# A change to a kernel

A Trainium2 kernel in raw Bass. Each change is traced through the code before it is run; then its result is given, and at the end why.

## The inputs

From the reference program:

~~~python
kernel_name = 'mk_seq_postln_d1_jaxref_r8_2f11e6'
_drawn_inputs = setup_inputs
def setup_inputs(seed: int=0):
    np.random.seed(seed)
    _w = jnp.asarray
    def _L0_attn_setup():
        import jax, jax.numpy as jnp
        import numpy as np
        EMBED = 128
        WIN = 128
        NUM_HEADS = 16
        HQ = 16
        HKV = 4
        HEAD_DIM = EMBED // NUM_HEADS
        G = HQ // HKV
        key = jax.random.key(seed)
        k = jax.random.split(key, 5)
        B, S = (1, 256)
        x = jax.random.normal(k[0], (B, S, EMBED), dtype=jnp.float32)
        Wq = jax.random.normal(k[1], (HQ * HEAD_DIM, EMBED), dtype=jnp.float32) * 0.02
        Wk = jax.random.normal(k[2], (HKV * HEAD_DIM, EMBED), dtype=jnp.float32) * 0.02
        Wv = jax.random.normal(k[3], (HKV * HEAD_DIM, EMBED), dtype=jnp.float32) * 0.02
        Wo = jax.random.normal(k[4], (EMBED, HQ * HEAD_DIM), dtype=jnp.float32) * 0.02
        return {'x': x, 'Wq': Wq, 'Wk': Wk, 'Wv': Wv, 'Wo': Wo}
    _L0_attn_in = _L0_attn_setup()
    def _L0_ffn_setup():
        import jax, jax.numpy as jnp
        import numpy as np
        TOP_K = 2
        key = jax.random.key(seed)
        ks = jax.random.split(key, 5)
        B, T, D, E, F = (2, 256, 128, 8, 256)
        scale_d = 1.0 / np.sqrt(D)
        scale_f = 1.0 / np.sqrt(F)
        return {'x': jax.random.normal(ks[0], (B, T, D), jnp.float32), 'kernel_router_DE': jax.random.normal(ks[1], (D, E), jnp.float32) * scale_d, 'kernel_gating_EDF': jax.random.normal(ks[2], (E, D, F), jnp.float32) * scale_d, 'kernel_up_EDF': jax.random.normal(ks[3], (E, D, F), jnp.float32) * scale_d, 'kernel_down_EFD': jax.random.normal(ks[4], (E, F, D), jnp.float32) * scale_f}
    _L0_ffn_in = _L0_ffn_setup()
    _d = {'L0_attn_x': _L0_attn_in['x'], 'L0_attn_Wq': _L0_attn_in['Wq'], 'L0_attn_Wk': _L0_attn_in['Wk'], 'L0_attn_Wv': _L0_attn_in['Wv'], 'L0_attn_Wo': _L0_attn_in['Wo'], 'L0_ffn_kernel_router_DE': _L0_ffn_in['kernel_router_DE'], 'L0_ffn_kernel_gating_EDF': _L0_ffn_in['kernel_gating_EDF'], 'L0_ffn_kernel_up_EDF': _L0_ffn_in['kernel_up_EDF'], 'L0_ffn_kernel_down_EFD': _L0_ffn_in['kernel_down_EFD']}
    _x0 = _d['L0_attn_x']
    _d['L0_attn_x'] = jax.random.normal(jax.random.fold_in(jax.random.key(seed), 1), (2, 2048, 128), dtype=_x0.dtype)
    del _x0
    return _d
def setup_inputs(seed=0):
    import zlib
    import numpy as np
    out = dict(_drawn_inputs(seed))
    spreads = {}
    factors = {'L0_attn_Wq': 8.0, 'L0_attn_Wk': 8.0, 'L0_attn_Wv': 2.886}
    for name, (base, spread) in spreads.items():
        noise = np.random.default_rng([zlib.crc32(name.encode()), seed]).standard_normal(out[name].shape)
        drawn = base * np.exp(spread * noise) if base else spread * noise
        out[name] = jnp.asarray(drawn.astype(out[name].dtype))
    for name, factor in factors.items():
        out[name] = (out[name] * factor).astype(out[name].dtype)
    return out
~~~

## The kernel

This version passes the check below. Parts that the changes do not touch are left out, as marked.

~~~python
from contextlib import ExitStack
import numpy as np
import concourse.bass as bass
from concourse import mybir
F32 = mybir.dt.float32
F32R = mybir.dt.float32r
BF16 = mybir.dt.bfloat16
I32 = mybir.dt.int32
ALU = mybir.AluOpType
ACT = mybir.ActivationFunctionType
AX = mybir.AxisListType
P = 128
D = 128
SEQ = 2048
NB = 2
TOK = NB * SEQ
NT = TOK // P
TPS = SEQ // P
KV, G, HD = 4, 4, 8
NR, NV = 2, 2
GT = 4 * P
NGR = TOK // GT
TC = G * P
E, F = 8, 256
FH = F // P
NH = E * FH
SCALE = 1.0 / float(np.sqrt(np.float32(HD)))
BIG = 1e30
EPS = 1e-5
RSQRT_SEED = 0x5F3759DF
KA, KB = 48, 50
RING = 8
RT_OPS = 21
RT_TILES = 8
SL_OPS = 8
TB_OPS = 19
TB_ROWS = 13
PARTS = [(0, 16), (16, 24), (24, 32)]
NPH = len(PARTS)
CAP = SEQ + P
NJ = SEQ // P
SLOTS = 40
BLOCKS = [2 * (b - a) + E for a, b in PARTS]
UNIT = [(ph, i) for ph in range(NPH) for i in range(BLOCKS[ph] // 2)]
EW = 5 * F
ROWS = E * CAP + E * P
NU = len(UNIT)
LAST_UNIT = [max(k for k in range(NU) if UNIT[k][0] == ph) for ph in range(NPH)]
XIN, YOUT, YIN = 6, 8, 16
SETS = [(0, TPS)] + [(t, t + 4) for t in range(TPS, NT, 4)]
CB_TILE, CB_SET = 4, 12
def combined_before(t):
    return CB_TILE * t + CB_SET * sum(b <= t for a, b in SETS)
def set_of(t):
    return next(i for i, (a, b) in enumerate(SETS) if a <= t < b)
def part_of(t):
    return next(ph for ph, (a, b) in enumerate(PARTS) if a <= t < b)
def groups(ph):
    return PARTS[ph][0] // RT_TILES, PARTS[ph][1] // RT_TILES
C_ID = 0
C_REV = C_ID + P
C_ADD = C_REV + E
C_DREP = C_ADD + 32
C_SEL = C_DREP + 32
C_VSEL = C_SEL + 2
C_BLK = C_VSEL + 2
C_ROW = C_BLK + 16
C_LO = C_ROW + 2
C_RUN = C_LO + 2
C_J = C_RUN + E
C_LE = C_J + NJ
C_I = C_LE + E * E
C_IROW = C_I + SLOTS
C_F32_END = C_IROW + SLOTS
C_ONEQ = C_F32_END
C_AL = C_ONEQ + P
C_AR = C_AL + 32
C_ONEK = C_AR + 32
C_BL = C_ONEK + P
C_BR = C_BL + 64
C_BEFORE = C_BR + 64
C_ALL = C_BEFORE + P
C_END = C_ALL + P
M_ONEQ, M_AL, M_AR, M_ONEK, M_BL, M_BR, M_BEFORE, M_ALL, M_END = (
    c - C_ONEQ for c in (C_ONEQ, C_AL, C_AR, C_ONEK, C_BL, C_BR, C_BEFORE, C_ALL, C_END))
FIRST = -2
def first_of_batch(t):
    return t % TPS == 0
def last_of_batch(t):
    return t % TPS == TPS - 1
def a_items(t):
    return [0, 1, 2, 3] + ([] if last_of_batch(t) else [4])
def b_items(t):
    return [i for i in range(5) if not (i == 0 and first_of_batch(t)) and not (i == 3 and last_of_batch(t))]
ITEMS = []
# ... lines 96 to 100 left out
AT = {it: n for n, it in enumerate(ITEMS)}
COUNT = {}
# ... lines 103 to 105 left out
N_A = sum(it[0] == "A" for it in ITEMS)
N_B = len(ITEMS) - N_A
def b_done(t):
    return COUNT["B", t, b_items(t)[-1]]
def rounds(t):
    full = [i for i in b_items(t) if i < 4]
    halves = ([] if first_of_batch(t) else [(4, 0)]) + ([] if last_of_batch(t) else [(4, 1)])
    pieces = [(i, None) for i in full] + halves
    if len(full) == 3:
        pieces = [(full[0], None), (full[1], None), (full[2], None), halves[0]]
    return [pieces[n:n + 2] for n in range(0, len(pieces), 2)]
ROUND_AT = {}
# ... lines 118 to 120 left out
ITEM_ROUND = {}
# ... lines 122 to 125 left out
B_LIST = [it for it in ITEMS if it[0] == "B"]
def ln_group(s):
    m = (s - 5) // 4
    return m if (s - 5) % 4 == 0 and 0 <= m < NGR else None
def x_tile(s):
    t = s - 6
    return t if 0 <= t < NT else None
def lg_group(s):
    m = (s - 10) // 4
    return m if (s - 10) % 4 == 0 and 0 <= m < NGR else None
RT_AT, RANK_AT, SLOT_AT = {}, {}, {}
for m_ in range(NT // RT_TILES):
    s_ = 8 * m_ + 15
    if m_ < NT // RT_TILES - 2:
        RT_AT.update({s_: (m_, (0, 2), (2, 4), (4, 6)), s_ + 1: (m_, (6, 11), (11, 12), (12, 13)),
                      s_ + 2: (m_, (13, 18), (18, 20), (20, 21))})
        RANK_AT[s_ + 2] = m_
        SLOT_AT[s_ + 3] = m_
    else:
        last_ = m_ == NT // RT_TILES - 1
        RT_AT.update({s_: (m_, (0, 2), (2, 2), (2, 2)), s_ + 1: (m_, (2, 7), (7, 7), (7, 7)),
                      s_ + 2: (m_, (7, 12), (12, 12), (12, 12)), s_ + 3: (m_, (12, 18), (18, 18), (18, 18)),
                      s_ + 4: (m_, (18, 21), (21, 21), (21, 21))} if last_ else
                     {s_: (m_, (0, 2), (2, 9), (9, 18)), s_ + 1: (m_, (18, 18), (18, 21), (21, 21))})
        RANK_AT[s_ + 1 + 3 * last_] = m_
        SLOT_AT[s_ + 2 + 3 * last_] = m_
EXP_AT = {s_: (e[0], 0) for s_, e in RT_AT.items() if e[1][0] == 0}
EXP_AT.update({s_ - (e[1][0] == 18 and e[0] == NT // RT_TILES - 1): (e[0], 1) for s_, e in RT_AT.items()
               if any(a_ <= 18 < b_ for a_, b_ in e[1:])})
def projected(s):
    for n in range(1, NGR):
        for what, at in (("q", max(4 * n - 7, FIRST)), ("k", 4 * n - 5), ("v", 4 * n - 4)):
            if s == at:
                return n, what
    return None
TAIL_END = NT + 13
SMALL, STEP_OF = {}, {}
for s_ in range(FIRST, TAIL_END):
    if 0 <= s_ + 1 < NT:
        SMALL["nm", s_ + 1] = len(SMALL) + 1
    if x_tile(s_) is not None:
        SMALL["x1T", x_tile(s_)] = len(SMALL) + 1
    if projected(s_) is not None:
        SMALL[projected(s_)[::-1]] = len(SMALL) + 1
    if lg_group(s_) is not None:
        SMALL["lg", lg_group(s_)] = len(SMALL) + 1
    if s_ in RANK_AT:
        SMALL["rk", RANK_AT[s_]] = len(SMALL) + 1
    for key_ in SMALL:
        STEP_OF.setdefault(key_, s_)
def k_ready(n):
    return 5 * n + 4
def attention_moe(nc, x, xT, wq, wk, wv, wo, wr, wgu, wd, consts, out, q_scr, xs, ys):
    with ExitStack() as ctx:
        def sb(name, shape, dt=F32):
            return ctx.enter_context(nc.sbuf_tensor(name, shape, dt))
        def sem(name):
            return ctx.enter_context(nc.semaphore(name))
        cst = sb("cst", [P, C_F32_END])
# ... lines 185 to 187 left out
        mask = sb("mask", [P, M_END], BF16)
# ... lines 189 to 210 left out
        rden = sb("rden", [P, P])
        attT = sb("attT", [P, P])
        st6 = sb("st6", [P, 4, 6])
        mv = sb("mv", [P, 2, 4, 2])
        nw = sb("nw", [P, 2, 3, 4])
        mv2 = sb("mv2", [P, NT, 2])
        nw2 = sb("nw2", [P, 3, NT])
        x1T = sb("x1T", [P, 8 * P])
        lgs = sb("lgs", [P, NT, E])
        rt = sb("rt", [P, 8, RT_TILES, E])
        rs = sb("rs", [P, 9, RT_TILES])
        msk = sb("msk", [P, RT_TILES, E], BF16)
        rk = sb("rk", [P, RT_TILES + 1, E])
        run = sb("run", [P, NPH, E])
        choice = sb("choice", [P, NT, 2, E])
        wts = sb("wts", [P, NT, 2])
        place = sb("place", [P, NT, 2])
        slot = sb("slot", [P, NT, 2], I32)
        ends = sb("ends", [P, NPH, E], I32)
        none = sb("none", [P, D])
        ge = sb("ge", [P, SLOTS, E])
        tb = sb("tb", [P, SLOTS, E])
        tv = sb("tv", [P, 5, E])
        ti = sb("ti", [P, 3, SLOTS])
        tab = sb("tab", [P, NPH, 2, SLOTS], I32)
# ... lines 236 to 247 left out
        pX = [ctx.enter_context(nc.psum_tensor(f"pX{i}", [P, 2, 512], F32)) for i in range(3)]
        pV = ctx.enter_context(nc.psum_tensor("pV", [P, 512], F32))
        pM = ctx.enter_context(nc.psum_tensor("pM", [P, 512], F32))
# ... lines 251 to 263 left out
        m_psum = sem("m_psum")
        m_evac = sem("m_evac")
# ... lines 266 to 290 left out
        rt_ops = sem("rt_ops")
        rt_exp = sem("rt_exp")
        s_none = sem("s_none")
        sl_ops = sem("sl_ops")
# ... lines 295 to 313 left out
        def wait(eng, s, n):
            if n > 0:
                eng.wait_ge(s, n)
        def pair(item):
            return pX[AT[item] % 3]
        def wait_pair(eng, item):
            n = AT[item] - 3
            if n >= 0:
                old = ITEMS[n]
                eng.wait_ge(a_max if old[0] == "A" else exp_done, COUNT[old])
        def tile(t):
            return xr[:, t, :]
        def rows_done(eng, ph):
            last = LAST_UNIT[ph] + 1
            for j in range(YOUT):
                wait(eng, s_ys[j], 16 * len(range(j, last, YOUT)))
        def rows_combined(eng, t):
            eng.wait_ge(cb_ops, combined_before(t) + 2)
        def write_queries(eng, n, j):
            for g in range(G):
                eng.dma_start(q_scr[n % 2][j].rearrange("a p c g t -> (a p) c g t")[:, :, g, :],
                              (qh, ql)[j][32 * g:32 * g + 32, :].bitcast(F32).rearrange("p (c t) -> p c t", t=32)
                              ).then_inc(q_out, 16)
        def read_queries(eng, n, j):
            for pr in range(NR):
                row = 64 * pr + 16 * j
                eng.dma_start(q[row:row + 16, n % 2].bitcast(F32).rearrange("p s c -> p (s c)"),
                              q_scr[n % 2][(0, 1, 0)[j], pr].rearrange("p c g t -> p (c g t)")).then_inc(q_in, 16)
        NORMS = 12
        TABLE_0 = {27: (0, 5), 30: (5, 13), 31: (13, TB_OPS)}
        ZEROS_AT = (10, 22)
        TABLE_AT = (4, 18)
        COMBINE_AT = []
        for t in range(NT):
            COMBINE_AT.append(max([LAST_UNIT[part_of(t)] + 6] + [n + 1 for n in COMBINE_AT[-1:]]))
        MOE_STEPS = {k: NT + i for i, k in enumerate((0, 1, 3, 4, 5, 6, 7, 8, 9, 10, 11, 12, 13))}
        block = ctx.enter_context(nc.Block())
        @block.sync
        def _(sp):
            xg = xT.rearrange("d (n t) -> d n t", t=2 * GT)
            sp.dma_start(xt[:, 0, :], xg[:, 0, :]).then_inc(xt_in, 16)
            sp.dma_start(wq_sb[:], wq).then_inc(s_wq, 16)
            sp.dma_start(wk_sb[:], wk).then_inc(s_wk, 16)
            sp.dma_start(cst[:], consts[:, 0:C_F32_END]).then_inc(s_cst, 16)
            sp.dma_start(wv_sb[:], wv).then_inc(s_wv, 16)
            sp.wait_ge(xt_in, 16)
            sp.dma_start(xt[:, 1, :], xg[:, 1, :]).then_inc(xt_in, 16)
            def queries_out(n):
                wait(sp, q_in, 96 * n)
                for j in range(2):
                    sp.wait_ge(q_split, 2 * n + j + 1)
                    write_queries(sp, n, j)
            def queries_in(n):
                sp.wait_ge(q_out, 128 * (n + 1))
                if n >= 2:
                    sp.wait_ge(b_psum, b_done(4 * (n - 2) + 3))
                for j in range(3):
                    read_queries(sp, n, j)
            def rows_at(places, most):
                return nc.values_load_multi_w_load_instructions(
                    places, engines=[mybir.EngineType.SP], min_val=0, max_val=most,
                    skip_runtime_bounds_check_because="counts of at most 2048 tokens an expert, made on the chip")[1]
            def zeros_last(ph):
                sp.wait_ge(s_none, 1)
                sp.dma_start(xs[ph][E * CAP:, :].rearrange("(j p) c -> p j c", p=P),
                             none[:].rearrange("p (o c) -> p o c", o=1).broadcast_to([P, E, D])).then_inc(s_fill[ph], 16)
            def zeros_behind(ph, first, last):
                if first == 0:
                    sp.wait_ge(sl_ops, groups(ph)[1] * SL_OPS)
                for row in rows_at(ends[0:1, ph, first:last], E * CAP - P):
                    sp.dma_start(xs[ph][bass.ds(row, P), :], none[:]).then_inc(s_fill[ph], 16)
            def step(s):
                if 0 <= s + 1 < NT:
                    a = s + 1
                    sp.wait_ge(m_evac, SMALL["nm", a])
                    wait(sp, nm_in, 64 * a)
                    for v in range(KV):
# ... lines 391 to 394 left out
                for n in range(1, NGR):
# ... lines 396 to 399 left out
                    if s == 4 * n - 4 and n + 1 < NGR:
                        sp.wait_ge(m_evac, SMALL["v", n])
                        sp.wait_ge(xt_in, 16 * (n + 1))
                        sp.dma_start(xt[:, (n + 1) % 2, :], xg[:, n + 1, :]).then_inc(xt_in, 16)
# ... lines 404 to 423 left out
            def rows_in(k):
                ph, i = UNIT[k]
                if i == 0:
                    sp.wait_ge(tb_ops, ph * TB_OPS + TB_ROWS)
                    sp.wait_ge(s_xs[ph], 32 * (PARTS[ph][1] - PARTS[ph][0]))
                    sp.wait_ge(s_fill[ph], 16 * (E + 1))
                if k == 0:
                    sp.wait_ge(m_evac, SMALL["v", NGR - 1])
                if k >= XIN:
                    sp.wait_ge(t_psum, k - XIN + 1)
                for h, row in enumerate(rows_at(tab[0:1, ph, 0, 2 * i:2 * i + 2], ROWS - P)):
                    sp.dma_start(xin[:, k % XIN, h], xs[ph][bass.ds(row, P), :]).then_inc(s_xin[k % XIN], 16)
            def results_out(b, g):
                t = 16 * b + 4 * g
                sp.wait_ge(n2_done, t + 4)
                sp.dma_start(out.rearrange("(t p) d -> p t d", p=P)[:, t:t + 4, :], xr[:, t:t + 4, :]).then_inc(s_out, 16)
            for k in range(NU):
                for ph in range(1, NPH):
                    e = 2 * (k - ZEROS_AT[ph - 1])
                    if 0 <= e < E:
                        zeros_behind(ph, e, e + 2)
                rows_in(k)
            for b in range(NB):
                for g in range(4):
                    results_out(b, g)
            sp.wait_ge(s_out, 16 * NGR)
        @block.gpsimd
        def _(pool):
            pool.memset(nmz[:].bitcast(F32), 0.0).then_inc(s_zero, 1)
            pool.memset(vx[:], 0.0).then_inc(s_zero, 1)
            pool.memset(none[:], 0.0).then_inc(s_none, 1)
            def spread_keys(n, v):
                c0 = (16 * n) % (SEQ // 32)
                return pool.tensor_scalar(kx[:, c0:c0 + 16, v, :], kh[:].bitcast(F32).rearrange("p (c k) -> p c k", k=32),
                                          cst[:, C_ROW + v:C_ROW + v + 1], cst[:, C_SEL + v:C_SEL + v + 1],
                                          ALU.mult, ALU.add)
            def spread_values(n):
                if n >= 4:
                    t = min(4 * (n - 4) + 4, TPS - 1)
                    pool.wait_ge(pv_done, ROUND_AT[t, len(rounds(t)) - 1])
                c0 = (8 * n) % (SEQ // 64)
                pool.tensor_tensor(
                    vx[:, c0:c0 + 8, :, 0:16], vs[:].rearrange("p c (a e) -> p c a e", a=NR),
                    cst[:, C_BLK:C_BLK + 16].rearrange("p (c a e) -> p c a e", c=1, a=1).broadcast_to([P, 8, NR, 16]),
                    ALU.mult).then_inc(v_done, 1)
            def project(n, what):
                if what == "k":
                    done = k_ready(n - 1)
                    pool.wait_ge(m_evac, SMALL["k", n])
                    pool.wait_ge(k_ops, done)
                    pool.tensor_copy(kh[:], ks[:]).then_inc(k_ops, 1)
# ... lines 475 to 483 left out
                if what == "q":
                    pool.wait_ge(m_evac, SMALL["q", n])
                    pool.wait_ge(q_out, 128 * n)
                    pool.tensor_copy(qh[:], qs[:]).then_inc(q_split, 1)
                    pool.wait_ge(q_split, 2 * n + 1)
                    pool.tensor_tensor(ql[:], qs[:], qh[:].bitcast(F32), ALU.subtract).then_inc(q_split, 1)
                if what == "v":
                    pool.wait_ge(m_evac, SMALL["v", n])
                    spread_values(n)
            pool.wait_ge(s_cst, 16)
# ... lines 494 to 498 left out
            def norm(m):
                a, y, h = (nw[:, m % 2, i, :] for i in range(3))
                pool.wait_ge(ln_seed, 2 * m + 2)
                for n in range(NORMS):
# ... lines 503 to 507 left out
                    elif n % 4 == 2:
                        op = pool.tensor_scalar(h, h, -0.5, 1.5, ALU.mult, ALU.add)
                    else:
                        op = pool.tensor_tensor(y, y, h, ALU.mult)
                    op.then_inc(ln_ops, 1)
                pool.wait_ge(ln_ops, m * NORMS + NORMS)
                for i in range(4):
                    pool.tensor_scalar(tile(4 * m + i), tile(4 * m + i), mv[:, m % 2, i, 0:1], y[:, i:i + 1],
                                       ALU.subtract, ALU.mult).then_inc(x1_done, 1)
            def split_weights(c):
                rows = raw[:].rearrange("p (e f) -> p e f", e=2)
                hi, lo = (we_parts[:, 2 * c:2 * c + 2, i * 2 * F:(i + 1) * 2 * F] for i in range(2))
                pool.wait_ge(s_raw, 16 * c + 16)
                pool.tensor_copy(hi, rows).then_inc(s_split, 1)
                pool.wait_ge(s_split, 2 * c + 1)
                pool.tensor_tensor(lo, rows, hi.bitcast(F32), ALU.subtract).then_inc(s_split, 1)
            def sort_rows(t):
                ph, m = part_of(t), t // RT_TILES
                if t % RT_TILES == 0:
                    pool.wait_ge(sl_ops, (m + 1) * SL_OPS)
                pool.wait_ge(x1_done, t + 1)
                for k in range(2):
                    pool.indirect_dma_start(xs[ph][:, :], bass.IndirectOffsetOnAxis(ap=slot[:, t, k:k + 1], axis=0),
                                            tile(t), None, bounds_check=ROWS - 1,
                                            oob_is_err=False).then_inc(s_xs[ph], 16)
            def rows_back(t):
                ph = part_of(t)
                if t == PARTS[ph][0]:
                    pool.wait_ge(tb_ops, (ph + 1) * TB_OPS)
                    rows_done(pool, ph)
                if t >= YIN:
                    rows_combined(pool, t - YIN)
                for k in range(2):
                    pool.indirect_dma_start(yin[:, t % YIN, k, :], None, ys[ph][:, :],
                                            bass.IndirectOffsetOnAxis(ap=source[:, t, k:k + 1], axis=0),
                                            bounds_check=BLOCKS[ph] * P - 1, oob_is_err=False).then_inc(s_yin[t % YIN], 16)
            def step(s):
                if projected(s) is not None:
                    project(*projected(s))
                if s == 28:
# ... lines 548 to 571 left out
        def _(pe):
            def q_cols(t, rows, pr, a, b):
                return q[64 * pr:64 * pr + rows, (t // 4) % 2, t % 4, a * P:b * P]
            def k_cols(rows, pr, a, b):
                return kx[64 * pr:64 * pr + rows, a:b].rearrange("p c v k -> p (c v k)")
            def mask_rows(pr, a, b):
                return mask[64 * pr:64 * pr + 64, a:b]
# ... lines 579 to 610 left out
            def scores_b(t, i):
# ... lines 612 to 616 left out
                wait_pair(pe, item)
                def triangle(pr, a, b, cols):
                    return pe.matmul(bank[:, pr, a * P:b * P].rearrange("p (c g t) -> p c g t", g=G, t=32),
                                     mask_rows(pr, M_ONEK, M_ONEK + P),
                                     mask_rows(pr, cols, cols + 32 * (b - a)).rearrange(
                                         "p (c o t) -> p c o t", o=1, t=32).broadcast_to([64, b - a, G, 32]),
                                     start=False, stop=True, skip_group_check=True)
# ... lines 624 to 664 left out
            def maxima(a):
                pe.wait_ge(nm_done, a + 1)
                return pe.matmul(pM[:, 0:P], nmz[:, a % 2, :], identr[:], start=True, stop=True,
                                 skip_group_check=True)
            def sums(t):
                pe.wait_ge(oT_done, t + 1)
                for at, cols in ((0, C_ADD), (P, C_DREP)):
                    for g in range(G):
                        mm = pe.matmul(pV[32 * g:32 * g + 32, at:at + P], cst[:, cols:cols + 32],
                                       po[:].rearrange("p (c g t) -> p c g t", c=4, g=G)[:, :, g, :], start=at == 0, stop=True, skip_group_check=True)
                mm.then_inc(nd_psum, 1)
            def output(t):
                pe.wait_ge(att_done, t + 1)
                pe.matmul(pM[:, 256:384], attT[:], wo_sb[:], start=True, stop=True,
                          skip_group_check=True).then_inc(y_psum, 1)
            def turn(t):
                pe.wait_ge(x1_done, t + 1)
                return pe.transpose(pM[:, P:2 * P], tile(t), ident)
            def logits(m):
                pe.wait_ge(m_evac, SMALL["x1T", 4 * m + 3])
                for t in range(4 * m, 4 * m + 4):
                    mm = pe.matmul(pM[:, (t % 4) * E:(t % 4 + 1) * E], x1T[:, t % 8 * P:(t % 8 + 1) * P], wr_sb[:],
                                   start=t % 4 == 0, stop=True, skip_group_check=True)
                mm.then_inc(m_psum, 1)
            def ranks(m):
                pe.wait_ge(rt_ops, m * RT_OPS + 17)
                cols = pM[:, 0:(RT_TILES + 1) * E].rearrange("p (t e) -> p t e", e=E)
                pe.matmul(cols[:, 0:RT_TILES], mask[:, M_BEFORE:M_BEFORE + P], msk[:], start=True, stop=True,
                          skip_group_check=True)
                for t in range(RT_TILES):
                    n = RT_TILES - t
                    mm = pe.matmul(cols[:, t + 1:], mask[:, M_ALL:M_ALL + P],
                                   msk[:, t:t + 1, :].broadcast_to([P, n, E]), start=False, stop=True,
                                   skip_group_check=True)
                mm.then_inc(m_psum, 1)
            def tokens(n):
                return xt[:, n % 2, :].rearrange("p (c o k) -> p c o k", o=2, k=32)[:, :, 0, :]
            def values_of(bank, n):
                for c in range(8):
                    mm = pe.matmul(bank[:, c * 32:(c + 1) * 32], xt[:, n % 2, c * P:(c + 1) * P], wv_sb[:],
                                   start=c == 0, stop=True, skip_group_check=True)
                return mm
            def project(n, what):
                pe.wait_ge(xt_in, 16 * (n + 1))
                if what == "k":
                    mm = pe.matmul(pM[:], wk_sb[:], tokens(n), start=True, stop=True, skip_group_check=True)
                elif what == "q":
                    mm = pe.matmul(pM[:], wq_sb[:], tokens(n), start=True, stop=True, skip_group_check=True)
                else:
                    mm = values_of(pM, n)
                mm.then_inc(m_psum, 1)
            def a_item(t, i):
                if 0 <= t < NT and i in a_items(t):
                    scores_a(t, i)
            def b_item(t, i):
                if 0 <= t < NT and i in b_items(t):
                    scores_b(t, i)
            def has(t):
                return 0 <= t < NT
            def step(s):
# ... lines 725 to 733 left out
                if has(s + 1) or x_tile(s) is not None:
                    wait(pe, z_done, min(s - 1, NT))
                    at = SMALL["nm", s + 1] if has(s + 1) else SMALL["x1T", x_tile(s)]
                    wait(pe, m_evac, at - 1)
                if has(s + 1):
                    mm = maxima(s + 1)
                if x_tile(s) is not None:
                    mm = turn(x_tile(s))
                if has(s + 1) or x_tile(s) is not None:
                    mm.then_inc(m_psum, int(has(s + 1)) + int(x_tile(s) is not None))
                a_item(s + 2, 1)
                b_item(s, 1)
# ... lines 746 to 750 left out
                if projected(s) is not None:
                    wait(pe, m_evac, SMALL[projected(s)[::-1]] - 1)
                    project(*projected(s))
                if lg_group(s) is not None:
                    pe.wait_ge(m_evac, SMALL["lg", lg_group(s)] - 1)
                    logits(lg_group(s))
                if s in RANK_AT:
                    wait(pe, z_done, min(s - 1, NT))
                    pe.wait_ge(m_evac, SMALL["rk", RANK_AT[s]] - 1)
                    ranks(RANK_AT[s])
                b_item(s, 2)
# ... lines 762 to 765 left out
                if has(s - 1):
                    wait(pe, m_evac, max((SMALL[key] for key in SMALL if STEP_OF[key] <= s), default=0))
                    output(s - 1)
                if has(s):
                    values(s, 0)
            pe.wait_ge(xt_in, 16)
            pe.wait_ge(s_wq, 16)
            pe.matmul(pX[0][:, 0, :], wq_sb[:], tokens(0), start=True, stop=True, skip_group_check=True).then_inc(p0_psum, 1)
            pe.wait_ge(s_wk, 16)
            pe.matmul(pX[0][:, 1, :], wk_sb[:], tokens(0), start=True, stop=True, skip_group_check=True).then_inc(p0_psum, 1)
            pe.wait_ge(s_wv, 16)
            values_of(pX[1][:, 0, :], 0).then_inc(p0_psum, 1)
# ... lines 778 to 787 left out
            def turn_rows(k):
                pe.wait_ge(s_xin[k % XIN], 32 * (k // XIN + 1))
                wait(pe, xl_done, k)
                for h in range(2):
                    mm = pe.transpose(pX[2][:, 0, h * P:(h + 1) * P], xin[:, k % XIN, h, :], ident)
                mm.then_inc(t_psum, 1)
# ... lines 794 to 811 left out
            def turn_hidden(k):
                pe.wait_ge(h_done, k + 1)
                wait(pe, hT_done, k)
                if k == 0:
                    pe.wait_ge(att_done, NT)
                for i in range(2 * FH):
                    mm = pe.transpose(pV[:, i * P:(i + 1) * P], hid[:, k % 2, i * P:(i + 1) * P], ident)
                mm.then_inc(hT_psum, 1)
            def down(k):
                pe.wait_ge(hT_done, k + 1)
                wait(pe, y_done, k)
                for h in range(2):
                    for f in range(FH):
                        at = (FH * h + f) * P
                        mm = pe.matmul(pX[2][:, 1, h * D:(h + 1) * D], hidT[:, k % 2, at:at + P],
                                       we[:].bitcast(F32)[:, bass.ds(expert[k, h] + 4 * F + f * D, D)], start=at == 0,
                                       stop=True, skip_group_check=True)
                mm.then_inc(d_psum, 1)
# ... lines 830 to 844 left out
        def _(act):
# ... lines 846 to 858 left out
            act.activation(kx[:, 0:16, 0, :], kh[:].bitcast(F32).rearrange("p (c k) -> p c k", k=32), ACT.Identity,
                           bias=cst[:, C_SEL:C_SEL + 1], scale=cst[:, C_ROW:C_ROW + 1]).then_inc(k_ops, 1)
            act.copy(identr[:], ident).then_inc(s_const, 1)
            act.wait_ge(s_zero, 2)
            for v in range(NV):
                act.activation(vx[:, :, :, 16 + v], ident[:, 0:64].rearrange("p (c r) -> p c r", r=NR), ACT.Identity,
                               bias=cst[:, C_VSEL + v:C_VSEL + v + 1], scale=0.0).then_inc(s_const, 1)
            act.wait_ge(s_mask, 16)
            act.copy(mask[:], mraw[:]).then_inc(s_const, 1)
            act.wait_ge(q_out, 128)
            read_queries(act, 0, 1)
            def project(n, what):
                act.wait_ge(m_psum, SMALL[what, n])
                if what == "k":
                    act.wait_ge(k_ops, k_ready(n - 1))
                    act.activation(ks[:], pM[:], ACT.Copy).then_inc(m_evac, 1)
                elif what == "q":
                    act.wait_ge(q_split, 2 * n)
                    act.activation(qs[:], pM[:], ACT.Copy, scale=SCALE).then_inc(m_evac, 1)
                else:
                    act.wait_ge(v_done, n)
                    act.activation(vs[:].rearrange("p c e -> p (c e)"), pM[:, 0:256], ACT.Copy).then_inc(m_evac, 1)
            def exps(t, i):
                if not (0 <= t < NT and i in b_items(t)):
                    return
                item = ("B", t, i)
                n = COUNT[item]
                act.wait_ge(b_psum, n)
                if n > RING:
                    old = B_LIST[n - 1 - RING]
                    act.wait_ge(pv_done, ITEM_ROUND[old[1], old[2]])
                dst = probs[:, (n - 1) % RING]
                src = pair(item)
                if i == 4 and (first_of_batch(t) or last_of_batch(t)):
                    cols = slice(256, 512) if first_of_batch(t) else slice(0, 256)
                    act.activation(dst[:, :, cols], src[:, :, cols], ACT.Exp).then_inc(exp_done, 1)
                else:
                    act.activation(dst, src[:], ACT.Exp).then_inc(exp_done, 1)
            def step(s):
                exps(s, 0)
                if 0 <= s - 1 < NT:
                    act.wait_ge(pv_done, ROUND_AT[s - 1, len(rounds(s - 1)) - 1])
                    wait(act, nd_psum, s - 1)
                    act.copy(po[:], pV[:]).then_inc(oT_done, 1)
                if 0 <= s + 1 < NT:
                    a = s + 1
                    act.wait_ge(m_psum, SMALL["x1T", x_tile(s)] if x_tile(s) is not None else SMALL["nm", a])
                    wait(act, nm_in, 64 * (a - 1))
                    act.activation(stage[:, a % 2, :], pM[0:4 * KV, 0:P], ACT.Copy).then_inc(m_evac, 1)
                t = x_tile(s)
                if t is not None:
                    act.wait_ge(m_psum, SMALL["x1T", t])
                    act.copy(x1T[:, t % 8 * P:(t % 8 + 1) * P], pM[:, P:2 * P]).then_inc(m_evac, 1)
                exps(s, 1)
                if projected(s) is not None:
                    project(*projected(s))
                m = lg_group(s)
                if m is not None:
                    act.wait_ge(m_psum, SMALL["lg", m])
                    act.copy(lgs[:, 4 * m:4 * m + 4, :], pM[:, 0:4 * E].rearrange("p (t e) -> p t e", e=E)).then_inc(m_evac, 1)
                m = RANK_AT.get(s)
                if m is not None:
                    act.wait_ge(m_psum, SMALL["rk", m])
                    wait(act, sl_ops, m * SL_OPS)
                    act.copy(rk[:], pM[:, 0:(RT_TILES + 1) * E].rearrange("p (t e) -> p t e", e=E)).then_inc(m_evac, 1)
                exps(s, 2)
                exps(s, 3)
                if s <= NT:
                    routing_exps(s)
                exps(s, 4)
            def routing_exps(s):
                if s in EXP_AT:
                    m, second = EXP_AT[s]
                    if not second:
                        act.wait_ge(rt_ops, m * RT_OPS + 2)
                        act.activation(rt[:, 1], rt[:, 0], ACT.Exp).then_inc(rt_exp, 1)
                    else:
                        act.wait_ge(rt_ops, m * RT_OPS + 18)
                        act.activation(rs[:, 7, :], rs[:, 6, :], ACT.Exp).then_inc(rt_exp, 1)
            for s in range(FIRST, NT):
                step(s)
            act.wait_ge(pv_done, ROUND_AT[NT - 1, 0])
            def round_rows(k):
                act.wait_ge(t_psum, k + 1)
                wait(act, g_psum, k - 1)
                if k == 0:
                    act.wait_ge(q_out, 128 * NGR)
                act.copy(xh[:, k % 2, :], pX[2][:, 0, 0:2 * P]).then_inc(xh_done, 1)
            def silu(k):
                if k == 0:
                    act.wait_ge(pv_done, len(ROUND_AT))
                act.wait_ge(g_psum, k + 1)
                wait(act, h_done, k - 1)
                act.activation(sg[:, k % 2, :].rearrange("p (h f) -> p h f", h=2), pX[k % 2][:, :, 0:F],
                               ACT.Silu).then_inc(sg_done, 1)
            def hidden_out(k):
                act.wait_ge(hT_psum, k + 1)
                wait(act, d_psum, k - 1)
                act.copy(hidT[:, k % 2, :], pV[:]).then_inc(hT_done, 1)
            def rows_made(k):
                act.wait_ge(d_psum, k + 1)
                if k >= YOUT:
                    act.wait_ge(s_ys[k % YOUT], 16 * (k // YOUT))
                act.copy(ysb[:, k % YOUT].rearrange("p h d -> p (h d)"), pX[2][:, 1, 0:2 * D]).then_inc(y_done, 1)
                ph, i = UNIT[k]
                act.wait_ge(y_done, k + 1)
                act.dma_start(ys[ph].rearrange("(i h p) d -> i p h d", h=2, p=P)[i], ysb[:, k % YOUT]).then_inc(s_ys[k % YOUT], 16)
            def normalised(t):
                if t in (a for a, b in SETS):
                    act.wait_ge(cb_ops, combined_before(SETS[set_of(t)][1]))
                act.activation(tile(t), tile(t), ACT.Identity, bias=nw2[:, 2, t:t + 1],
                               scale=nw2[:, 1, t:t + 1]).then_inc(n2_done, 1)
# ... lines 971 to 989 left out
        def _(dve):
            def each(v):
                return v.rearrange("p (t o) -> p t o", o=1).broadcast_to([P, RT_TILES, E])
            def rt_op(m, n):
# ... lines 994 to 999 left out
                if n == 0:
                    dve.wait_ge(m_evac, SMALL["lg", 2 * m + 1])
                if n == 2:
                    dve.wait_ge(rt_exp, m * 2 + 1)
                if n == 18:
                    dve.wait_ge(rt_exp, m * 2 + 2)
                wait(dve, rt_ops, m * RT_OPS + n)
                def largest(dst, src):
                    return dve.tensor_reduce(dst, src, AX.X, ALU.max)
# ... lines 1009 to 1038 left out
                elif n == 15:
                    op = dve.tensor_tensor(one2, key, each(km), ALU.is_equal)
                elif n == 16:
                    op = dve.tensor_tensor(msk[:], one1, one2, ALU.add)
                elif n == 17:
                    op = dve.tensor_tensor(dm, m2, m1, ALU.subtract)
                elif n == 18:
                    op = dve.tensor_scalar(den, e2, 1.0, None, ALU.add)
                elif n == 19:
                    op = dve.reciprocal(w1, den)
                else:
                    op = dve.tensor_tensor(w2, e2, w1, ALU.mult)
                op.then_inc(rt_ops, 1)
            def slot_op(m, n):
                pos, part = (rt[:, i] for i in (6, 7))
                one1, one2 = (choice[:, m * RT_TILES:(m + 1) * RT_TILES, k, :] for k in range(2))
                spot = place[:, m * RT_TILES:(m + 1) * RT_TILES]
                ph = part_of(m * RT_TILES)
                before = cst[:, C_RUN:C_RUN + E] if m == groups(ph)[0] else run[:, ph, :]
                if n == 0:
                    dve.wait_ge(m_evac, SMALL["rk", m])
                wait(dve, sl_ops, m * SL_OPS + n)
                if n == 0:
                    op = dve.tensor_tensor(pos, rk[:, 0:RT_TILES, :],
                                           before.rearrange("p (o e) -> p o e", o=1).broadcast_to([P, RT_TILES, E]), ALU.add)
                elif n == 5:
                    op = dve.tensor_tensor(run[:, ph, :], rk[:, RT_TILES, :], before, ALU.add)
                elif n in (1, 3):
                    op = dve.tensor_tensor(part, pos, one1 if n == 1 else one2, ALU.mult)
                elif n == 6:
                    op = dve.tensor_copy(slot[:, m * RT_TILES:(m + 1) * RT_TILES], spot)
                elif n == 7:
                    op = dve.tensor_copy(ends[:, ph, :], run[:, ph, :])
                else:
                    op = dve.tensor_reduce(spot[:, :, n // 2 - 1], part, AX.X, ALU.add)
                op.then_inc(sl_ops, 1)
            def table_op(ph, n):
                nn, tl, ci, av, shift = (tv[:, i, :] for i in range(5))
                nt, nb = PARTS[ph][1] - PARTS[ph][0], BLOCKS[ph]
                counts = tb[:, 0:nt, :].rearrange("p a e -> p (a e)").rearrange("p (e j) -> p e j", j=nt)
                small = tb[:, 0:E, :]
                wide = tb[:, 0:nb, :]
                late = ge[:, 0:nb, :]
                moved = tb[:, 0:2 * nt, :]
                ex, row, by = (ti[:, i, 0:nb] for i in range(3))
                last = run[:, ph, :]
                tiles = slice(*PARTS[ph])
                def along(v, n):
                    return v.rearrange("p (o e) -> p o e", o=1).broadcast_to([P, n, v.shape[1]])
                def over(v, n):
                    return v.rearrange("p (i o) -> p i o", o=1).broadcast_to([P, v.shape[1], n])
                def const(c, n):
                    return cst[:, c:c + n]
                if n == 0:
                    dve.wait_ge(sl_ops, groups(ph)[1] * SL_OPS)
                wait(dve, tb_ops, ph * TB_OPS + n)
                if n == 0:
# ... lines 1096 to 1151 left out
            def negated(t):
                parts = 1 if last_of_batch(t) else 2
                dve.wait_ge(a_max, COUNT["A", t, a_items(t)[-1]])
                if t >= 2:
                    dve.wait_ge(m_psum, SMALL["nm", t - 2])
                dve.tensor_reduce(nmz[:, t % 2, 0:4 * KV].rearrange("p (r v c) -> p r c v", r=NR, v=NV),
                                  mp[:, t % 2, 0:parts].rearrange("p n r c v -> p r c v n"),
                                  AX.X, ALU.max, negate=True).then_inc(nm_done, 1)
            def step(s):
                t, a = s - 1, s + 2
# ... lines 1162 to 1173 left out
                if g is not None:
                    y = nw[:, g % 2, 1, :]
                    dve.wait_ge(mv_done, 4 * g + 4)
                    if g >= 2:
                        dve.wait_ge(x1_done, 4 * (g - 1))
                    dve.tensor_scalar(nw[:, g % 2, 0, :], mv[:, g % 2, :, 1], EPS, None, ALU.add).then_inc(ln_seed, 1)
                    dve.wait_ge(ln_seed, 2 * g + 1)
                    dve.tensor_scalar(y.bitcast(I32), nw[:, g % 2, 0, :].bitcast(I32), -0.5, float(RSQRT_SEED),
                                      ALU.mult, ALU.add).then_inc(ln_seed, 1)
                for n in range(*ops[0]):
                    rt_op(m, n)
# ... lines 1185 to 1200 left out
                if 0 <= t < NT:
                    if t % 4 == 0:
                        dve.wait_ge(s_z[t // 4 % 2], 16 * (t // 8 + 1))
                    dve.wait_ge(y_psum, t + 1)
                    dve.tensor_tensor(tile(t), pM[:, 256:384], tile(t), ALU.add).then_inc(z_done, 1)
                for n in range(*ops[1]):
                    rt_op(m, n)
# ... lines 1208 to 1219 left out
            dve.scalar_tensor_tensor(kh[:], kh[:].bitcast(F32), cst[:, C_LO + 1:C_LO + 2], pX[0][:, 1, :], ALU.mult,
                                     ALU.add).then_inc(k_ops, 1)
            for s in range(FIRST, NT):
                step(s)
            def rest_rows(k):
                dve.wait_ge(xh_done, k + 1)
                wait(dve, g_psum, k - 1)
                dve.tensor_tensor(xl[:, k % 2, :], pX[2][:, 0, 0:2 * P], xh[:, k % 2, :].bitcast(F32),
                                  ALU.subtract).then_inc(xl_done, 1)
            def hidden(k):
                dve.wait_ge(sg_done, k + 1)
                wait(dve, hT_psum, k - 1)
                dve.tensor_tensor(hid[:, k % 2, :].rearrange("p (h f) -> p h f", h=2),
                                  sg[:, k % 2, :].rearrange("p (h f) -> p h f", h=2), pX[k % 2][:, :, F:2 * F],
                                  ALU.mult).then_inc(h_done, 1)
# ... lines 1235 to 1251 left out
            def factors(i):
                first, last = SETS[i]
                a, y, h = (nw2[:, j, first:last] for j in range(3))
                for n in range(CB_SET):
                    dve.wait_ge(cb_ops, combined_before(last) - CB_SET + n)
                    if n == 0:
                        op = dve.tensor_scalar(a, mv2[:, first:last, 1], EPS, None, ALU.add)
# ... lines 1259 to 1290 left out
    cst = np.zeros((P, C_END), np.float32)
    cst[:, C_ID:C_ID + P] = np.eye(P)
    cst[:, C_REV:C_REV + E] = np.arange(E, 0, -1)
    for part in range(2):
# ... lines 1295 to 1328 left out
def kernel(L0_attn_x, L0_attn_Wq, L0_attn_Wk, L0_attn_Wv, L0_attn_Wo, L0_ffn_kernel_router_DE,
# ... lines 1330 to 1354 left out
    ins = [nc.dram_tensor(n, a.shape, mybir.dt.from_np(a.dtype), kind="ExternalInput").ap() for n, a in arrays.items()]
    out = nc.dram_tensor("out", (TOK, D), F32, kind="ExternalOutput").ap()
    q_scr = nc.dram_tensor("q_scr", (2, 2, NR, 16, GT // 32, G, 32), F32, kind="Internal").ap()
    xs = [nc.dram_tensor(f"xs{b}", (ROWS, D), F32, kind="Internal").ap() for b in range(NPH)]
    ys = [nc.dram_tensor(f"ys{b}", (BLOCKS[b] * P, D), F32, kind="Internal").ap() for b in range(NPH)]
# ... lines 1360 to 1363 left out
~~~

## The check

Each version is built for the chip and then run in the instruction-level simulator with its race detector on. The run must end, and the outputs must be finite and agree with the reference within bounds. A version can fail by a data race, a semaphore race, a deadlock, NaN or inf, wrong values, a read of memory that it has not written, or a refusal by the build. The simulator fills memory that was never written with NaN and refuses most reads of bytes that still belong to an earlier tile.

## Change 1, to the kernel above

~~~diff
--- before.py
+++ after.py
@@ -35,7 +35,7 @@
 SL_OPS = 8
 TB_OPS = 19
 TB_ROWS = 13
-PARTS = [(0, 16), (16, 24), (24, 32)]
+PARTS = [(0, 16), (16, 28), (28, 32)]
 NPH = len(PARTS)
 CAP = SEQ + P
 NJ = SEQ // P
@@ -55,8 +55,9 @@
     return next(i for i, (a, b) in enumerate(SETS) if a <= t < b)
 def part_of(t):
     return next(ph for ph, (a, b) in enumerate(PARTS) if a <= t < b)
+RANKED = [(0, 8), (8, 16), (16, 24), (24, 28), (28, 32)]
 def groups(ph):
-    return PARTS[ph][0] // RT_TILES, PARTS[ph][1] // RT_TILES
+    return [r for r, (a, b) in enumerate(RANKED) if a == PARTS[ph][0]][0], [r for r, (a, b) in enumerate(RANKED) if b == PARTS[ph][1]][0] + 1
 C_ID = 0
 C_REV = C_ID + P
 C_ADD = C_REV + E
@@ -149,6 +150,8 @@
                      {s_: (m_, (0, 2), (2, 9), (9, 18)), s_ + 1: (m_, (18, 18), (18, 21), (21, 21))})
         RANK_AT[s_ + 1 + 3 * last_] = m_
         SLOT_AT[s_ + 2 + 3 * last_] = m_
+RANK_AT[8 * (NT // RT_TILES) + 12] = len(RANKED) - 1
+SLOT_AT[8 * (NT // RT_TILES) + 13] = len(RANKED) - 1
 EXP_AT = {s_: (e[0], 0) for s_, e in RT_AT.items() if e[1][0] == 0}
 EXP_AT.update({s_ - (e[1][0] == 18 and e[0] == NT // RT_TILES - 1): (e[0], 1) for s_, e in RT_AT.items()
                if any(a_ <= 18 < b_ for a_, b_ in e[1:])})
@@ -158,7 +161,7 @@
             if s == at:
                 return n, what
     return None
-TAIL_END = NT + 13
+TAIL_END = NT + 14
 SMALL, STEP_OF = {}, {}
 for s_ in range(FIRST, TAIL_END):
     if 0 <= s_ + 1 < NT:
@@ -220,7 +223,7 @@
         rt = sb("rt", [P, 8, RT_TILES, E])
         rs = sb("rs", [P, 9, RT_TILES])
         msk = sb("msk", [P, RT_TILES, E], BF16)
-        rk = sb("rk", [P, RT_TILES + 1, E])
+        rk = sb("rk", [P, 2, RT_TILES + 1, E])
         run = sb("run", [P, NPH, E])
         choice = sb("choice", [P, NT, 2, E])
         wts = sb("wts", [P, NT, 2])
@@ -341,12 +344,12 @@
                               q_scr[n % 2][(0, 1, 0)[j], pr].rearrange("p c g t -> p (c g t)")).then_inc(q_in, 16)
         NORMS = 12
         TABLE_0 = {27: (0, 5), 30: (5, 13), 31: (13, TB_OPS)}
-        ZEROS_AT = (10, 22)
-        TABLE_AT = (4, 18)
+        ZEROS_AT = (19, 26)
+        TABLE_AT = (14, 18)
         COMBINE_AT = []
         for t in range(NT):
             COMBINE_AT.append(max([LAST_UNIT[part_of(t)] + 6] + [n + 1 for n in COMBINE_AT[-1:]]))
-        MOE_STEPS = {k: NT + i for i, k in enumerate((0, 1, 3, 4, 5, 6, 7, 8, 9, 10, 11, 12, 13))}
+        MOE_STEPS = {k: NT + i for i, k in enumerate((0, 1, 3, 4, 5, 6, 7, 8, 9, 10, 11, 12, 13, 14))}
         block = ctx.enter_context(nc.Block())
         @block.sync
         def _(sp):
@@ -439,9 +442,9 @@
                 sp.dma_start(out.rearrange("(t p) d -> p t d", p=P)[:, t:t + 4, :], xr[:, t:t + 4, :]).then_inc(s_out, 16)
             for k in range(NU):
                 for ph in range(1, NPH):
-                    e = 2 * (k - ZEROS_AT[ph - 1])
+                    e = 4 * (k - ZEROS_AT[ph - 1])
                     if 0 <= e < E:
-                        zeros_behind(ph, e, e + 2)
+                        zeros_behind(ph, e, e + 4)
                 rows_in(k)
             for b in range(NB):
                 for g in range(4):
@@ -522,9 +525,10 @@
                 pool.wait_ge(s_split, 2 * c + 1)
                 pool.tensor_tensor(lo, rows, hi.bitcast(F32), ALU.subtract).then_inc(s_split, 1)
             def sort_rows(t):
-                ph, m = part_of(t), t // RT_TILES
-                if t % RT_TILES == 0:
-                    pool.wait_ge(sl_ops, (m + 1) * SL_OPS)
+                ph = part_of(t)
+                for r, (first, last) in enumerate(RANKED):
+                    if t == first:
+                        pool.wait_ge(sl_ops, (r + 1) * SL_OPS)
                 pool.wait_ge(x1_done, t + 1)
                 for k in range(2):
                     pool.indirect_dma_start(xs[ph][:, :], bass.IndirectOffsetOnAxis(ap=slot[:, t, k:k + 1], axis=0),
@@ -686,15 +690,16 @@
                     mm = pe.matmul(pM[:, (t % 4) * E:(t % 4 + 1) * E], x1T[:, t % 8 * P:(t % 8 + 1) * P], wr_sb[:],
                                    start=t % 4 == 0, stop=True, skip_group_check=True)
                 mm.then_inc(m_psum, 1)
-            def ranks(m):
-                pe.wait_ge(rt_ops, m * RT_OPS + 17)
-                cols = pM[:, 0:(RT_TILES + 1) * E].rearrange("p (t e) -> p t e", e=E)
-                pe.matmul(cols[:, 0:RT_TILES], mask[:, M_BEFORE:M_BEFORE + P], msk[:], start=True, stop=True,
+            def ranks(r):
+                first, last = RANKED[r]
+                nt, at = last - first, first % RT_TILES
+                pe.wait_ge(rt_ops, first // RT_TILES * RT_OPS + 17)
+                cols = pM[:, 0:(nt + 1) * E].rearrange("p (t e) -> p t e", e=E)
+                pe.matmul(cols[:, 0:nt], mask[:, M_BEFORE:M_BEFORE + P], msk[:, at:at + nt, :], start=True, stop=True,
                           skip_group_check=True)
-                for t in range(RT_TILES):
-                    n = RT_TILES - t
+                for t in range(nt):
                     mm = pe.matmul(cols[:, t + 1:], mask[:, M_ALL:M_ALL + P],
-                                   msk[:, t:t + 1, :].broadcast_to([P, n, E]), start=False, stop=True,
+                                   msk[:, at + t:at + t + 1, :].broadcast_to([P, nt - t, E]), start=False, stop=True,
                                    skip_group_check=True)
                 mm.then_inc(m_psum, 1)
             def tokens(n):
@@ -916,11 +921,12 @@
                 if m is not None:
                     act.wait_ge(m_psum, SMALL["lg", m])
                     act.copy(lgs[:, 4 * m:4 * m + 4, :], pM[:, 0:4 * E].rearrange("p (t e) -> p t e", e=E)).then_inc(m_evac, 1)
-                m = RANK_AT.get(s)
-                if m is not None:
-                    act.wait_ge(m_psum, SMALL["rk", m])
-                    wait(act, sl_ops, m * SL_OPS)
-                    act.copy(rk[:], pM[:, 0:(RT_TILES + 1) * E].rearrange("p (t e) -> p t e", e=E)).then_inc(m_evac, 1)
+                r = RANK_AT.get(s)
+                if r is not None:
+                    n = RANKED[r][1] - RANKED[r][0] + 1
+                    act.wait_ge(m_psum, SMALL["rk", r])
+                    wait(act, sl_ops, (r - 1) * SL_OPS)
+                    act.copy(rk[:, r % 2, 0:n], pM[:, 0:n * E].rearrange("p (t e) -> p t e", e=E)).then_inc(m_evac, 1)
                 exps(s, 2)
                 exps(s, 3)
                 if s <= NT:
@@ -1049,24 +1055,26 @@
                 else:
                     op = dve.tensor_tensor(w2, e2, w1, ALU.mult)
                 op.then_inc(rt_ops, 1)
-            def slot_op(m, n):
-                pos, part = (rt[:, i] for i in (6, 7))
-                one1, one2 = (choice[:, m * RT_TILES:(m + 1) * RT_TILES, k, :] for k in range(2))
-                spot = place[:, m * RT_TILES:(m + 1) * RT_TILES]
-                ph = part_of(m * RT_TILES)
-                before = cst[:, C_RUN:C_RUN + E] if m == groups(ph)[0] else run[:, ph, :]
+            def slot_op(r, n):
+                first, last = RANKED[r]
+                nt = last - first
+                pos, part = (rt[:, i, 0:nt] for i in (6, 7))
+                one1, one2 = (choice[:, first:last, k, :] for k in range(2))
+                spot = place[:, first:last]
+                ph = part_of(first)
+                before = cst[:, C_RUN:C_RUN + E] if r == groups(ph)[0] else run[:, ph, :]
                 if n == 0:
-                    dve.wait_ge(m_evac, SMALL["rk", m])
-                wait(dve, sl_ops, m * SL_OPS + n)
+                    dve.wait_ge(m_evac, SMALL["rk", r])
+                wait(dve, sl_ops, r * SL_OPS + n)
                 if n == 0:
-                    op = dve.tensor_tensor(pos, rk[:, 0:RT_TILES, :],
-                                           before.rearrange("p (o e) -> p o e", o=1).broadcast_to([P, RT_TILES, E]), ALU.add)
+                    op = dve.tensor_tensor(pos, rk[:, r % 2, 0:nt, :],
+                                           before.rearrange("p (o e) -> p o e", o=1).broadcast_to([P, nt, E]), ALU.add)
                 elif n == 5:
-                    op = dve.tensor_tensor(run[:, ph, :], rk[:, RT_TILES, :], before, ALU.add)
+                    op = dve.tensor_tensor(run[:, ph, :], rk[:, r % 2, nt, :], before, ALU.add)
                 elif n in (1, 3):
                     op = dve.tensor_tensor(part, pos, one1 if n == 1 else one2, ALU.mult)
                 elif n == 6:
-                    op = dve.tensor_copy(slot[:, m * RT_TILES:(m + 1) * RT_TILES], spot)
+                    op = dve.tensor_copy(slot[:, first:last], spot)
                 elif n == 7:
                     op = dve.tensor_copy(ends[:, ph, :], run[:, ph, :])
                 else:
~~~

### Trace

1. The hunks, in order.
- `PARTS` becomes (0,16), (16,28), (28,32). This alters `BLOCKS`, `UNIT`, `LAST_UNIT` and the `ys` shapes.
- `RANKED` has five ranges, and `groups` looks up indices in it.
- `RANK_AT[44] = 4` and `SLOT_AT[45] = 4` are added; `TAIL_END` is 46.
- `rk` gets a second slot.
- `ZEROS_AT`, `TABLE_AT` and `MOE_STEPS` (key 14) change.
- SP fills four rows a unit from `ends`, with waits on `sl_ops` and increments on `s_fill`.
- `sort_rows` waits on `sl_ops` by range.
- `ranks` is PE work in bank `pM`, reading `msk`.
- The ACT copy to `rk[:, r % 2, 0:n]` waits on `sl_ops`.
- `slot_op` on DVE works by range, over `rt`, `choice`, `place`, `run`, `slot`, `ends`.

2. Derived numbers. `BLOCKS` = 2·16+8 = 40, 2·12+8 = 32, 2·4+8 = 16, all even and at most `SLOTS` = 40. Units are 20+16+8 = 44, as before (20+12+12). `LAST_UNIT` = 19, 35, 43. `groups(0)` = (0, 2), `groups(1)` = (2, 4), `groups(2)` = (4, 5). The `sl_ops` ends of the phases are therefore 16, 32 and 40.

3. Step schedule. The loop gives ranks at 17, 25, 32, 43 and slots at 18, 26, 33, 44. The additions give rank 4 at 44 and slot 4 at 45. `MOE_STEPS` has 14 keys: k=0→32, 1→33, 3→34, …, 13→44, 14→45. So step 45 exists, and `range(FIRST, 46)` gives `SMALL["rk", 4]` a number. The call sites in the tail are in left-out lines; PE and ACT `step` guard their other work (`has`, `0 <= t < NT`, `s <= NT`).

4. `ranks`, first trip r=0: nt=8, at=0, `cols` 9 groups, as in the old code. r=3: first=24, nt=4, at=0, wait 3·21+17 = 80. The first matmul writes groups 0..3 with `start=True`; t=0 adds to groups 1..4 (4 groups, broadcast `nt - t` = 4), and t=3 to group 4 alone. Group 4 is first met with its bit cleared and is overwritten, then accumulated: the Trainium skill's PSUM page says `first_mm` clears the whole bank's bits. r=4: first=28, at=4, `msk[:, 4:8]`, the same wait on 80, which covers op 16 that writes `msk`. Shapes agree and the total lands in group nt.

5. Can rank 4 overwrite `pM` before rank 3 is copied? `step` has `pe.wait_ge(m_evac, SMALL["rk", RANK_AT[s]] - 1)`, and no key lies between rk 3 and rk 4, because the last `nm` is at s=30, x1T at 37 and lg at 38. That value is exactly the copy of rank 3. The `z_done` wait uses `min(s - 1, NT)` = 32, which is reachable.

6. The ACT wait fell from `m * SL_OPS` to `(r - 1) * SL_OPS`. Is a slot of `rk` overwritten early? r=2 writes slot 0, last read by `slot_op(0, 0)` and `slot_op(0, 5)`; the wait is 8, the end of range 0. r=4 also writes slot 0, last read by range 2; the wait is 24, its end. r=0 and 1 give values not above zero and need none. The second slot carries the protection the weaker wait drops. Copy sizes: n=9 for eight tiles, n=5 for four; `pM[:, 0:40]` as [5, 8] fits.

7. `slot_op`. r=2: first=16, `ph`=1, r equals `groups(1)[0]`, so `before` is the constant. r=3: first=24, ph=1, so `before` is `run[:, 1]`, written at r=2 op 5; op 0 of r=3 waits `sl_ops` 24. r=4: ph=2, r=4=`groups(2)[0]`, constant again. Op 5 reads `rk[:, r % 2, nt, :]`: index 8 or 4, both filled by the copy. `pos` and `part` are [P, nt, E], matching `choice[:, first:last, k, :]`; `spot[:, :, 0]` and `[:, :, 1]` are [P, nt]. Each op waits for the preceding count, so the same-engine hazard that the Trainium skill's VectorE page describes is met by `wait(dve, sl_ops, r * SL_OPS + n)`.

8. `sort_rows`: t=0 waits 8, t=16 waits 24, t=24 waits 32, t=28 waits 40. For t=25..27 the Pool queue has already passed the wait at 24. Op 6 wrote `slot[:, first:last]` before those values. Its call times are left out. Can Pool blocked at t=28 hold DVE short of step 45? Units up to 14 belong to phase 0, whose rows depend on tiles 0..15 only; the printed lines show no cycle.

9. SP zeros. k=19: e=0, rows 0..4 of phase 1; k=20: e=4, rows 4..8, and only then `rows_in(20)`, which waits `s_fill[1]` ≥ 144: one from `zeros_last` and eight here. Phase 2 fills at k=26 and 27, before unit 36. At k=19 the wait is `sl_ops` 32, produced at step 44, unit 13; at k=26 it is 40, produced at unit 14. Unit 13's rows were issued earlier in the same SP loop, so no circle arises. Four values a load instead of two gives the same total of loads.

10. `s_xs` targets: phase 1 gets 12 tiles × 32 = 384, phase 2 gets 128; each tile's two DMAs add 32 to the semaphore of `part_of(t)`. They agree.

11. Tables. Phase 1 starts at unit 14 and waits `sl_ops` 32, already issued on DVE at unit 13. Phase 2 starts at 18 and waits 40, issued at 14. Unit 20 needs `tb_ops` 32 and unit 36 needs 51. Would the tables interleave? How many units one table takes is in left-out lines; a spread beyond four units could make `table_op(2, 0)` wait on ops behind it in the same queue. `TABLE_0` uses three pieces, but that does not settle it. Shapes: nt=12 gives `counts` 12 rows, `moved` 24, `wide` 32; nt=4 gives 4, 8, 16; all within 40. `C_J` holds 16 entries, at least nt.

12. Results and combining. `rows_done` for phase 1 uses last=36: `s_ys[0..3]` wait 80, `s_ys[4..7]` wait 64. Unit 36 increments `s_ys[4]` only after ACT waits 64, so the counts stay ordered. `COMBINE_AT`: tiles 0..15 at 25..40, tile 16 at max(41, 41) = 41, tile 27 at 52, tile 28 at max(49, 53) = 53, ending at 56. The old partition gave the same list.

13. `rk` grows by 288 bytes a partition; the total cannot be formed from the printed lines, and the growth is small.

14. Weighing. No printed line yields a fault. The riskiest new access is the ACT write of `rk` slot 0 for r=4 with the weakened wait; `wait(act, sl_ops, (r - 1) * SL_OPS)` closes it. What remains open is the unseen spread of the table ops and the unseen callers that index `SLOT_AT`; a fault there would show as a deadlock or a build failure. The forecast is a pass.

Verdict before the run: it passes the check (chance of passing: 80 in 100).

### Result

The version passed the check. It also gave the right result on a Trainium2 chip.

## Why change 1 passed

A near version deadlocked:

~~~text
DeadlockException: Deadlock detected!
simulate(): machine quiescent with 10 timeline(s) still parked — deadlock:
  Core 0: DVE waits for ACT, ACT waits for DVE.
  Core 0: DVE is stuck at I-11790 (EventSemaphore, just before kernel.py:1235): xh_done (Sem159) is 14 and must be >= 15. ACT I-10063 (TensorCopy, kernel.py:952) would add 1, but comes 2 instructions after I-10060, where ACT is stuck; 29 more instructions would add to it.
  Core 0: ACT is stuck at I-10060 (TensorCopy, kernel.py:929): sl_ops (Sem144) is 24 and must be >= 32. DVE I-11797 (TensorTensor, kernel.py:1070) would add 1, but comes 5 instructions after I-11790, where DVE is stuck; 15 more instructions would add to it.
[cut]
~~~

From that version to this one:

~~~diff
--- before.py
+++ after.py
@@ -224,5 +224,5 @@
         rs = sb("rs", [P, 9, RT_TILES])
         msk = sb("msk", [P, RT_TILES, E], BF16)
-        rk = sb("rk", [P, RT_TILES + 1, E])
+        rk = sb("rk", [P, 2, RT_TILES + 1, E])
         run = sb("run", [P, NPH, E])
         choice = sb("choice", [P, NT, 2, E])
@@ -926,6 +926,6 @@
                     n = RANKED[r][1] - RANKED[r][0] + 1
                     act.wait_ge(m_psum, SMALL["rk", r])
-                    wait(act, sl_ops, r * SL_OPS)
-                    act.copy(rk[:, 0:n], pM[:, 0:n * E].rearrange("p (t e) -> p t e", e=E)).then_inc(m_evac, 1)
+                    wait(act, sl_ops, (r - 1) * SL_OPS)
+                    act.copy(rk[:, r % 2, 0:n], pM[:, 0:n * E].rearrange("p (t e) -> p t e", e=E)).then_inc(m_evac, 1)
                 exps(s, 2)
                 exps(s, 3)
@@ -1068,8 +1068,8 @@
                 wait(dve, sl_ops, r * SL_OPS + n)
                 if n == 0:
-                    op = dve.tensor_tensor(pos, rk[:, 0:nt, :],
+                    op = dve.tensor_tensor(pos, rk[:, r % 2, 0:nt, :],
                                            before.rearrange("p (o e) -> p o e", o=1).broadcast_to([P, nt, E]), ALU.add)
                 elif n == 5:
-                    op = dve.tensor_tensor(run[:, ph, :], rk[:, nt, :], before, ALU.add)
+                    op = dve.tensor_tensor(run[:, ph, :], rk[:, r % 2, nt, :], before, ALU.add)
                 elif n in (1, 3):
                     op = dve.tensor_tensor(part, pos, one1 if n == 1 else one2, ALU.mult)
~~~

The weak place is the tail, where ranks 3 and 4 are copied one step apart: `RANK_AT` gives 43 and 44, `SLOT_AT` gives 44 and 45. ACT copies rank 4 before DVE has run `slot_op(3, …)`.

In the near version `rk` has one slot, so the copy for r=4 needs `wait(act, sl_ops, r * SL_OPS)`, that is 32, the end of range 3. The message shows ACT stuck at 24 of 32. The DVE op that would add to `sl_ops` comes 5 instructions after the one where DVE is stuck. DVE waits for `xh_done` 15, which ACT's `round_rows` adds 2 instructions after its own blocked copy. Each queue is in order, so the two wait for each other for ever.

The passing version gives `rk` two slots. Rank 4 writes slot 0, last read by `slot_op(2, 5)`, and `wait(act, sl_ops, (r - 1) * SL_OPS)` asks for 24, which the message shows already reached. Rank 3 stays intact in slot 1 until its slot ops read it. In the kernel before the change the last two ranks fell at 32 (`s_ + 1` with `s_` = 31) and 43, with slots at 33 and 44, so range 2 was placed long before rank 3 was copied.

The rule, from code and message: a wait for a buffer's release must not need work queued behind what the waiter itself feeds only after that wait.

The trace in hindsight. The forecast was right. Step 6 decided it: r=4 writes slot 0, "the wait is 24, its end", and the second slot carries the protection. It asked only about overwriting; that the older wait of 32 would deadlock ACT against DVE was not seen. Step 3 had the adjacent steps 43 and 44 but drew no consequence.

False steps: none that bears on the verdict. Step 9's "same total of loads" holds only for the values read, eight a phase; the calls of `rows_at` for the zeros fall from four to two for each of phases 1 and 2. Recounted: `LAST_UNIT` 19, 35, 43; `sl_ops` ends 16, 32, 40; `s_fill` 144; `rk` growth 288 bytes.

Steps 3, 8 and 11 rested on left-out callers and on the unseen spread of the table ops; the pass settles those doubts for the simulator, and the chip run gave the right result too. Step 14 named the riskiest access correctly.

To carry over. When a change brings two uses of a single buffer into adjacent steps, check whether the producer's release wait needs consumer work queued behind an instruction that the producer itself must feed after that wait; if so, a second slot with the wait one use older is one way to keep it live.
